# A change to a kernel

A Trainium2 kernel in Tile. Each change is traced through the code before it is run; then its result is given, and at the end why.

## The inputs

From the reference program:

~~~python
kernel_name = 'mk_adj_resnorm_d2_adj_256_42c066'
~~~

The reference program's inputs, by name, type and shape:

~~~text
x: float32 [16, 1024, 256]
adj: float32 [16, 1024, 1024]
L0_gnn_W: float32 [256, 256]
L0_gnn_a1: float32 [256]
L0_gnn_a2: float32 [256]
L0_gnn_g1: float32 [1024]
L0_gnn_b1: float32 [1024]
L0_gnn_g2: float32 [1024]
L0_gnn_b2: float32 [1024]
L0_gnn_g3: float32 [256]
L0_gnn_b3: float32 [256]
L1_gnn_W: float32 [4, 256, 256]
L1_gnn_w1: float32 [4, 256]
L1_gnn_b1: float32 [4]
L1_gnn_w2: float32 [4, 256]
L1_gnn_b2: float32 [4]
L1_gnn_alpha: float32 [4]
L1_gnn_bias: float32 [4, 256]
~~~

## The kernel

This version passes the check below. Parts that the changes do not touch are left out, as marked.

~~~python
from contextlib import ExitStack
import concourse.bass as bass
import concourse.tile as tile
from concourse import mybir
from concourse.masks import make_identity
from concourse._compat import with_exitstack
F32 = mybir.dt.float32
BF16 = mybir.dt.bfloat16
F32R = mybir.dt.float32r
FP16 = mybir.dt.float16
I32 = mybir.dt.int32
U32 = mybir.dt.uint32
# ... lines 13 to 16 left out
P = 128
# ... lines 18 to 22 left out
def kernel_body(
# ... lines 24 to 42 left out
    bias: bass.AP,
    out: bass.AP,
):
    nc = tc.nc
    B, N, F = x.shape
    H = W.shape[0]
    K = N // P
    C = F // P
    HALF = 512
    NH = N // HALF
    KH = HALF // P
    cpool = ctx.enter_context(tc.tile_pool(name="cpool", bufs=1))
# ... lines 55 to 60 left out
    s3 = cpool.tile([P, C], F32, name="s3")
# ... lines 62 to 91 left out
    QB, NB = 25, 5
# ... lines 93 to 113 left out
    with tc.tile_pool(name="ipool", bufs=1) as ipool:
# ... lines 115 to 149 left out
    def vectors1(wp, wbc):
        for fc in range(C):
            for s in range(2):
                for h in range(H):
                    prod = wp.tile([P, F], F32, tag="prod", name=f"wprod_{fc}_{s}_{h}", bufs=2)
                    nc.vector.tensor_tensor_reduce(
                        out=prod, in0=W1s[:, fc, h, :], in1=wbc[:, s, h, :], scale=1.0, scalar=0.0,
# ... lines 157 to 184 left out
    low = cpool.tile([P, K, 48], FP16, name="low")
# ... lines 186 to 190 left out
    t31 = cpool.tile([P, C], F32, name="t31")
    def constants1(wp):
# ... lines 193 to 195 left out
        for oc in range(C):
# ... lines 197 to 217 left out
        add = wp.tile([P, K, NB + 1], F32, name="add")
        pick = wp.tile([P, NB, QB], F32, name="pick")
        nc.vector.tensor_tensor(
            pick, ident[:, LO : LO + NB * QB].rearrange("p (q n) -> p n q", n=NB),
            bits.unsqueeze(1).to_broadcast([P, NB, QB]), ALU.mult,
        )
        nc.vector.tensor_reduce(add[:, 0, 0:NB], pick, AX.X, ALU.add)
# ... lines 225 to 230 left out
        last = wp.tile([P, K, 3], F32, name="last")
        nc.vector.tensor_tensor(
            last, rest.unsqueeze(1).to_broadcast([P, K, 3]),
            bits[:, 0 : 3 * K].rearrange("p (k q) -> p k q", q=3), ALU.mult,
        )
        nc.vector.tensor_reduce(add[:, :, NB], last, AX.X, ALU.add)
# ... lines 237 to 252 left out
        nc.vector.memset(low, 99.0)
# ... lines 254 to 269 left out
    def words_of(pc, rw, hf):
        for k in range(K):
            for q in range(KH):
                nc.tensor.matmul(
                    pc[:, k, q, :], rw[:, q, k * P : (k + 1) * P],
# ... lines 275 to 291 left out
    def parameters1():
        nc.sync.dma_start(bias1, bias.partition_broadcast(P))
# ... lines 294 to 300 left out
    with ExitStack() as l0:
        mpool = l0.enter_context(tc.tile_pool(name="mpool", bufs=3))
# ... lines 303 to 344 left out
        held = room()
# ... lines 346 to 349 left out
        with tc.tile_pool(name="apool", bufs=1) as apool, tc.tile_pool(
            name="aps", bufs=2, space=PSUM
        ) as aps, tc.tile_pool(name="aps_w", bufs=4, space=PSUM) as aps_w, tc.manual_schedule(
            engines=ORDERED
        ):
# ... lines 355 to 365 left out
            at = 0
# ... lines 367 to 369 left out
            ):
# ... lines 371 to 373 left out
                queue.dma_start(rows[not first][at : at + n, :], v.rearrange("(k p) -> k p", p=P))
                col[name] = (at, at + n)
                at += n
# ... lines 377 to 383 left out
            def turn(b, kk):
# ... lines 385 to 428 left out
            def finish(n):
# ... lines 430 to 439 left out
                for _ in range(CASTS.get(n, 1)):
# ... lines 441 to 470 left out
            turn(ORDER[0], 0)
            turn(ORDER[0], 1)
# ... lines 473 to 477 left out
            for n, (b, kk) in enumerate(items):
# ... lines 479 to 487 left out
                if n + 2 < len(items):
                    turn(*items[n + 2])
                if n == 5:
                    pv = aps.tile([P, P], F32, tag="aps", name="pv_1")
                    nc.tensor.transpose(pv, rows[1], ident)
                    nc.vector.tensor_copy(vecs[:, NA:at], pv[:, NA:at])
# ... lines 494 to 498 left out
        with tc.tile_pool(name="bpool", bufs=1) as bpool, tc.tile_pool(
            name="bps", bufs=2, space=PSUM
        ) as bps, tc.tile_pool(name="bps_t", bufs=2, space=PSUM) as bps_t, tc.tile_pool(
            name="bps_w", bufs=4, space=PSUM
        ) as bps_w, tc.manual_schedule(engines=ORDERED):
# ... lines 504 to 650 left out
                nc.vector.tensor_tensor(za, za, c1, ALU.mult)
                nc.vector.tensor_tensor(zb, s1_b, m2, ALU.mult)
                nc.vector.tensor_tensor(zb, zb, s1_b, ALU.mult)
                nc.vector.tensor_tensor(za, za, zb, ALU.add)
                nc.vector.tensor_reduce(res[:, 1], za, AX.X, ALU.add)
                return res
            def z_moments():
                t1 = small(qpool, "t1", [B])
                nc.vector.tensor_scalar(t1, p_mean, float(N), None, ALU.mult)
                t2 = small(qpool, "t2", [B])
                nc.vector.tensor_tensor(t2, p_mean, p_mean, ALU.mult)
                nc.vector.tensor_tensor(t2, t2, g_var, ALU.add)
                nc.vector.tensor_scalar(t2, t2, float(N), None, ALU.mult)
                return moments(
                    "zs", None,
                    t1.unsqueeze(1).to_broadcast([P, K, B]),
                    t2.unsqueeze(1).to_broadcast([P, K, B]),
                )
            for b in range(B):
                th = ths[b]
                ds = []
                for it in range(K):
                    d = bpool.tile([P, N], BF16, tag="d", name=f"d_{b}_{it}", bufs=2 * K)
                    if it < KV:
                        nc.vector.tensor_scalar(
                            d, th, ec[:, b, it : it + 1], 0.5, ALU.is_le, ALU.subtract
                        )
                    else:
                        nc.scalar.activation(
                            d, th, AF.Sign, bias=ec[:, b, it : it + 1], scale=-1.0
                        )
                    ds.append(d)
                if b == 0:
                    rest = small(qpool, "rest", [B, K])
                    for n, src in ((1, ec), (4, e2)):
                        nc.vector.tensor_copy(powers[:, :, :, n], src)
                        nc.vector.tensor_tensor(rest, src, powers[:, :, :, n], ALU.subtract)
                        nc.vector.tensor_copy(powers[:, :, :, n + 1], rest)
                        nc.vector.tensor_tensor(rest, rest, powers[:, :, :, n + 1], ALU.subtract)
                        nc.vector.tensor_copy(powers[:, :, :, n + 2], rest)
                    nc.vector.tensor_scalar(
                        powers[:, :, KV:, :], powers[:, :, KV:, :], 0.5, None, ALU.mult
                    )
                if b > 0:
                    compared(b - 1)
                if b == 1:
                    zs = z_moments()
                if b + 8 < B:
                    load_th(b + 8, nc.gpsimd)
                late.make(2 + (b % 2 == 0), True)
                if b == 2:
                    queries(0)
                    queries(1)
                pt = pts[b] = bps_t.tile([P, K, 8], F32, tag="t", name=f"pt2_{b}")
                for k in range(K):
                    for it in range(K):
                        nc.tensor.matmul(
                            pt[:, k, 0:7], ds[it][:, k * P : (k + 1) * P], powers[:, b, it, 0:7],
                            start=(it == 0), stop=(it == K - 1),
                        )
            assert late.n == LATE * K
            compared(B - 1)
        with tc.tile_pool(name="wk", bufs=1) as wk, tc.tile_pool(
            name="ps_a", bufs=6, space=PSUM
# ... lines 715 to 720 stand in the diff
            ems, es, sm, rd, hb, pds, rcs, sq = ({} for _ in range(8))
            def affine(t):
                if t < B * K:
                    b, k = divmod(t, K)
                    e = es[b, k] = wk.tile([P, N], F32, tag="e", name=f"e_{b}_{k}", bufs=4)
                    nc.scalar.activation(
                        e, ebs[b], AF.Identity, bias=c1[:, k, b : b + 1], scale=s1[:, k : k + 1]
                    )
            def leaky(t):
                if t < B * K:
                    e = es[divmod(t, K)]
                    nc.vector.scalar_tensor_tensor(e, e, SLOPE, e, ALU.mult, ALU.max)
            def exped(t):
                if t < B * K:
                    b, k = divmod(t, K)
                    e = es[b, k]
                    nc.scalar.activation(
                        e, e, AF.Exp, bias=v2[:, k : k + 1], scale=u2[:, k : k + 1]
                    )
            def masked(b, k):
                em = wk.tile([P, N], F32, tag="em", name=f"em_{b}_{k}", bufs=EM)
                nc.vector.tensor_tensor(em, es[b, k], mts[b][:, k, :], ALU.mult)
                ems[b, k] = em
            def summed(b, k):
                if k == 1:
                    sm[b] = wk.tile([P, N], F32, tag="sm", name=f"sm_{b}", bufs=2)
                    nc.vector.tensor_tensor(sm[b], es[b, 0], es[b, 1], ALU.add)
                elif k > 1:
                    nc.vector.tensor_tensor(sm[b], sm[b], es[b, k], ALU.add)
            def divisors(b):
                pds[b] = ps_s.tile([P, K], F32, tag="s", name=f"pd_{b}")
                for it in range(K):
                    nc.tensor.matmul(
                        pds[b][:, it : it + 1], sm[b][:, it * P : (it + 1) * P], ones[:, 0:1],
                        start=True, stop=True,
                    )
            def inverted(b):
                rcs[b] = wk.tile([P, K], F32, tag="rc", name=f"rc_{b}", bufs=2)
                nc.vector.reciprocal(rcs[b], pds[b])
            def spread(b):
                rd[b] = wk.tile([P, NH, K, P // 2], F32, tag="rd", name=f"rd_{b}", bufs=2)
                for hf in range(NH):
                    ps = ps_s.tile([P, HALF], F32, tag="s", name=f"prd_{b}_{hf}")
                    for k in range(KH):
                        nc.tensor.transpose(
                            ps[:, k * P : (k + 1) * P],
                            rcs[b][:, hf * KH + k : hf * KH + k + 1].to_broadcast([P, P]),
                            ident,
                        )
                    nc.scalar.copy(rd[b][:, hf], ps.rearrange("p (q k) -> p k q", k=K))
            acc = {}
            def aggregate(b, hf, k):
                for oc in range(C):
                    if k == 0:
                        acc[b, hf, oc] = ps_a.tile([P, K, P // 2], F32, tag="a", name=f"pa_{b}_{hf}_{oc}")
                    nc.tensor.matmul(
                        acc[b, hf, oc].rearrange("p k q -> p q k"),
                        wh[b][:, k, oc * P : (oc + 1) * P],
                        ems[b, k][:, hf * HALF : (hf + 1) * HALF].rearrange("p (q k) -> p q k", k=K),
                        start=(k == 0),
                        stop=(k == K - 1),
# ... lines 782 to 788 stand in the diff
                for oc in range(C):
                    nc.vector.tensor_tensor_reduce(
                        out=part[:, oc], in0=acc[b, hf, oc], in1=rd[b][:, hf], scale=1.0,
                        scalar=0.0, op0=ALU.mult, op1=ALU.add, accum_out=sums3[:, oc : oc + 1],
                    )
                nc.vector.tensor_scalar(mn3[:, n, :], sums3, -1.0 / HALF, None, ALU.mult)
                if hf == NH - 1:
                    nc.sync.dma_start(h_dram[b], hb[b])
            def squares(b, hf):
                part = hb[b].rearrange("p c (k q) -> p c k q", k=K)[:, :, :, hf * P // 2 : (hf + 1) * P // 2]
                n = b * NH + hf
                for oc in range(C):
                    dist = wk.tile([P, K, P // 2], BF16, tag="dist", name=f"dist_{b}_{hf}_{oc}", bufs=2)
                    nc.scalar.activation(
                        dist, part[:, oc], AF.Square, bias=mn3[:, n, oc : oc + 1], scale=1.0,
                        accum_out=sq3[:, n, oc : oc + 1],
                    )
            mts[1] = mask(mpool, 1, "mt0")
            for t in range(3):
                affine(t)
            rs = moments("rs2", sums[:, 0], sums[:, 1], sums[:, 2])
            nc.vector.tensor_tensor(
                rs, rs, sgn.unsqueeze(1).to_broadcast([P, 2, K]), ALU.mult
            )
            mv2 = small(qpool, "mv2", [2, K])
            for n, (of_z, of_r) in enumerate(((0.6, 0.8), (0.52, 0.96))):
                nc.vector.tensor_scalar(rs[:, n], rs[:, n], of_r / (B * N), None, ALU.mult)
                nc.vector.scalar_tensor_tensor(
                    mv2[:, n], zs[:, n], of_z / (B * N), rs[:, n], ALU.mult, ALU.add
                )
            var2 = small(qpool, "var2", [K])
            nc.vector.tensor_tensor(var2, mv2[:, 0], mv2[:, 0], ALU.mult)
            nc.vector.tensor_tensor(mv2[:, 1], mv2[:, 1], var2, ALU.subtract)
            inv_std(u2, mv2[:, 1], var2)
            for t in range(2):
                leaky(t)
            nc.vector.tensor_tensor(u2, u2, vec("g2"), ALU.mult)
            nc.vector.tensor_tensor(var2, mv2[:, 0], u2, ALU.mult)
            nc.vector.tensor_tensor(v2, vec("b2"), var2, ALU.subtract)
            exped(0)
            def ended(b, step):
                if not 0 <= b < B:
                    return
                if step == 0:
                    inverted(b)
                    spread(b)
                    aggregate(b, 1, K - 1)
                    if b + 2 < B:
                        load(b + 2)
                elif step == 1:
                    for hf in range(NH):
                        store(b, hf)
                else:
                    squares(b, step - 2)
            for b in range(B):
                for k in range(K):
                    t = b * K + k
                    exped(t + 1)
                    masked(b, k)
                    if k == 0:
                        ended(b - 1, 0)
                        if b + 2 < B:
                            mts[b + 2] = mask(mpool, b + 2, "mt0")
                        elif b + 2 == B:
                            rw = mpool.tile([P, K, N], BF16, tag="mt", name="rw_0")
                            nc.sync.dma_start(rw, adj16[0].rearrange("(p q) j -> p q j", q=K))
                    summed(b, k)
# ... lines 856 to 882 left out
            for hf in range(NH):
                pcs.append(ps_s.tile([P, K, KH, NB + 1], F32, tag="s", name=f"pc_0_{hf}"))
                words_of(pcs[hf], rw[:, hf * KH : (hf + 1) * KH], hf)
# ... lines 886 to 890 left out
            mv3 = wk.tile([P, C, 2], F32, name="mv3")
            var3 = wk.tile([P, C], F32, name="var3")
# ... lines 893 to 901 left out
            inv_std(s3, mv3[:, :, 1], var3)
            words_used(wt0.bitcast(I32), wl0)
            nc.vector.tensor_tensor(s3, s3, vec("g3"), ALU.mult)
            nc.vector.tensor_tensor(var3, mv3[:, :, 0], s3, ALU.mult)
            nc.vector.tensor_tensor(t3, vec("b3"), var3, ALU.subtract)
            nc.vector.tensor_scalar(t31, t3, 1.0, None, ALU.add)
    def dense(arm):
# ... lines 909 to 912 left out
        mpool = arm.enter_context(tc.tile_pool(name="mpool", bufs=2))
# ... lines 914 to 923 left out
        pk = arm.enter_context(tc.tile_pool(name="pk", bufs=1))
# ... lines 925 to 928 left out
        ps_s = arm.enter_context(tc.tile_pool(name="ps_s", bufs=2, space=PSUM))
        class Graph:
# ... lines 931 to 940 left out
            def elu(self, oc):
                hv = self.h[:, oc, :]
                hp = h2pool.tile([P, N], F32, tag="h", name=f"h2_{self.b}_{oc}")
                nc.sync.dma_start(hp, h_dram[self.b][:, oc])
                nc.scalar.copy(
                    hv.rearrange("p (q k) -> p q k", k=K),
                    hp.rearrange("p (k q) -> p q k", k=K),
                )
                m = pk.tile([P, N], F32, tag="hm", name=f"hm_{self.b}_{oc}", bufs=1)
                nc.scalar.activation(
                    m, hv, AF.Exp, bias=t3[:, oc : oc + 1], scale=s3[:, oc : oc + 1]
                )
                nc.vector.tensor_scalar(
                    hv, hv, s3[:, oc : oc + 1], t31[:, oc : oc + 1], ALU.mult, ALU.add
                )
                nc.vector.scalar_tensor_tensor(hv, m, 1.0, hv, ALU.min, ALU.max)
# ... lines 957 to 964 left out
            def residual(self, k):
# ... lines 966 to 971 left out
                xk = self.x[:, k, :]
                nc.vector.tensor_tensor(xk, pz, xk, ALU.add)
                st = pk.tile([P, 6], F32, tag="lst", name=f"lst_{nm}", bufs=4)
                nc.vector.bn_stats(st, xk)
                nc.vector.bn_aggr(self.mv[:, k, :], st)
            def norm(self):
                self.rs = pk.tile([P, 3, K], F32, tag="rs", name=f"rs_{self.b}", bufs=2)
                rs = self.rs
                inv_std(rs[:, 1, :], self.mv[:, :, 1], rs[:, 0, :])
                nc.vector.scalar_tensor_tensor(
                    rs[:, 2, :], self.mv[:, :, 0], -1.0, rs[:, 1, :], ALU.mult, ALU.mult
                )
            def scale(self, k):
                xk = self.x[:, k, :]
                nc.vector.tensor_scalar(
                    xk, xk, self.rs[:, 1, k : k + 1], self.rs[:, 2, k : k + 1], ALU.mult, ALU.add
                )
            def factors(self):
# ... lines 990 to 992 left out
                nc.vector.tensor_tensor(
                    self.f, self.f, self.rs[:, 1].unsqueeze(2).to_broadcast([P, K, 2 * H]), ALU.mult
# ... lines 995 to 1000 left out
                nc.scalar.activation(self.ce[:, 0], f2, AF.Exp, scale=SLOPE - 1.0)
# ... lines 1002 to 1005 left out
            def split(self, k):
# ... lines 1007 to 1009 left out
                xk = self.x[:, k, :]
                nc.scalar.copy(self.xs[:, k, 0, 0:F], xk)
                nc.vector.tensor_tensor(
                    self.xs[:, k, 1, 0:F], xk, self.xs[:, k, 0, 0:F].bitcast(F32), ALU.subtract
                )
            def total(self):
                b = self.b
                t = pk.tile([P, 4, F], F32, tag="hm", name=f"t_{b}", bufs=1)
# ... lines 1018 to 1063 left out
            def spread(self):
                e = pk.tile([P, H, K], F32, tag="e", name=f"e_{self.b}", bufs=2)
                nc.scalar.activation(
                    e, self.f[:, :, 0:H].rearrange("p k h -> p h k"), AF.Exp, scale=1.0 - SLOPE
# ... lines 1068 to 1089 left out
        class Slot:
# ... lines 1091 to 1094 left out
            def gather(self, ks):
# ... lines 1096 to 1112 left out
            def turn(self):
# ... lines 1114 to 1124 left out
        def epilogue(g, h, pair, pv):
# ... lines 1126 to 1133 left out
            nc.scalar.activation(m, v, AF.Exp, bias=neg1, scale=1.0)
# ... lines 1135 to 1149 left out
            rs = pk.tile([P, 3, 2], F32, tag="ors", name=f"ors_{nm}", bufs=2)
            inv_std(rs[:, 1, :], mv[:, :, 1], rs[:, 0, :])
            nc.vector.scalar_tensor_tensor(
                rs[:, 2, :], mv[:, :, 0], -1.0, rs[:, 1, :], ALU.mult, ALU.mult
            )
            for t in range(2):
                nc.vector.tensor_scalar(
                    acc[:, t], acc[:, t], rs[:, 1, t : t + 1], rs[:, 2, t : t + 1], ALU.mult, ALU.add
# ... lines 1158 to 1162 left out
        def side(g):
            steps = {n: [] for n in range(NS)}
            steps[1].append(g.load)
            for oc in range(C):
                steps[3 + oc].append(lambda oc=oc: g.elu(oc))
# ... lines 1168 to 1170 left out
            steps[13].append(g.norm)
            steps[13].append(g.factors)
            steps[13].append(g.spread)
            for k in range(K):
                steps[14 + k // 2].append(lambda k=k: g.scale(k))
            for k in range(K):
                steps[18 + k // 2].append(lambda k=k: g.split(k))
            steps[22].append(g.total)
# ... lines 1179 to 1202 left out
        last, pv, ready = None, None, None
        for u, (g, h, hf) in enumerate(units):
# ... lines 1205 to 1209 left out
            for t in range(KH):
                slot = Slot(g, h, hf * KH + t)
                slot.gather(range(0, KH))
                if last is not None:
                    last.mix()
                    last.turn()
                slot.gather(range(KH, K))
                if last is not None:
                    if last.it % 2 == 0:
                        pv = ps_v.tile([P, 2, F], F32, tag="v", name=f"pv_{last.nm}")
                    last.linear(pv)
# ... lines 1221 to 1228 left out
                for step in following.get(n, ()):
                    step()
                if last is not None and last.it % 2 == 1:
                    epilogue(last.g, last.h, last.it // 2, pv)
                last = slot
        last.mix()
        last.turn()
        last.linear(pv)
        epilogue(last.g, last.h, last.it // 2, pv)
    with ExitStack() as l1:
        xpool = l1.enter_context(tc.tile_pool(name="x1pool", bufs=4))
        hpool = l1.enter_context(tc.tile_pool(name="hpool", bufs=1))
        pk = l1.enter_context(tc.tile_pool(name="pk", bufs=1))
# ... lines 1242 to 1244 left out
        ps_s = l1.enter_context(tc.tile_pool(name="ps_s", bufs=2, space=PSUM))
        class Lists:
            def __init__(self, b):
                self.b, self.rw = b, {}
                if b == 0:
                    self.wt, self.wd, self.wl = wt0, wt0.bitcast(I32), wl0
            def load_rows(self, hf):
                self.rw[hf] = pk.tile([P, KH, N], BF16, tag="rw", name=f"rw_{self.b}_{hf}", bufs=2)
                nc.sync.dma_start(
                    self.rw[hf], adj16[self.b].rearrange("(p q) j -> p q j", q=K)[:, hf * KH : (hf + 1) * KH]
                )
            def words(self, hf):
                self.pc = ps_s.tile([P, K, KH, NB + 1], F32, tag="s", name=f"pc_{self.b}_{hf}")
                words_of(self.pc, self.rw[hf], hf)
# ... lines 1259 to 1265 left out
            def used(self):
                words_used(self.wd, self.wl)
            def places(self):
# ... lines 1269 to 1277 left out
            def placed(self):
# ... lines 1279 to 1285 left out
                nc.vector.tensor_copy(low[:, :, 0:NQ], pi)
            def low(self, part):
# ... lines 1288 to 1290 left out
                if part % 2 == 0:
                    self.B[hf] = pk.tile([P, KH * 6, 16, 8], FP16, tag="rw", name=f"B_{self.b}_{hf}", bufs=2)
                k0 = 2 * (part % 2)
                nc.vector.tensor_tensor(
                    self.B[hf][:, 6 * k0 : 6 * k0 + 12],
                    low[:, 2 * part : 2 * part + 2].rearrange("p k (g q) -> p (k g) q", q=8)
# ... lines 1297 to 1299 left out
            def high(self, part):
# ... lines 1301 to 1310 left out
            def higher(self):
# ... lines 1312 to 1321 left out
            def pick(self):
# ... lines 1323 to 1346 left out
            def summed(self):
# ... lines 1348 to 1358 left out
            def order(self):
# ... lines 1360 to 1378 left out
        for name, places in CHUNKS.items():
            for i, (q, level) in enumerate(places):
                OF[q].append((name, i))
        class Chunk:
            def __init__(self, g, name):
                self.g, self.nm, self.places = g, f"{g.b}_{name}", CHUNKS[name]
                self.n = len(self.places)
                self.big = str(self.n)
                self.u = K if name == "l" else self.places[0][0] // NB
            def fetch(self, i):
# ... lines 1389 to 1394 left out
                c = index(*self.places[i])
# ... lines 1396 to 1399 left out
            def weigh(self):
                n, xc, g = self.n, self.xc, self.g
                q0, q1 = self.places[0][0], self.places[-1][0]
                flat = xc.rearrange("p n w -> p (n w)")
                step = XW if q0 == q1 else XW + 1
                a = WB + q0
                wi = flat.bitcast(I32)[:, a : a + (n - 1) * step + 1 : step]
                mi = pk.tile([P, n, QB], I32, tag="mi" + self.big, name=f"mi_{self.nm}", bufs=1)
                nc.vector.tensor_tensor(
                    mi, wi.unsqueeze(2).to_broadcast([P, n, QB]),
                    ibits.unsqueeze(1).to_broadcast([P, n, QB]), ALU.bitwise_and,
                )
                yield
                w = self.w = pk.tile(
                    [P, n, H + 1, QB], F32, tag="w" + self.big, name=f"w_{self.nm}", bufs=3 if n == NB else 2
                )
                nc.scalar.copy(w[:, :, H, :], mi)
                A = g.A[self.u]
                if self.u == K:
                    nc.vector.memset(w[:, :, 0:H, QB - 1 : QB], 0.0)
                    nc.vector.tensor_tensor(
                        w[:, :, 0:H, 0 : 3 * K], A.unsqueeze(1).to_broadcast([P, n, H, 3 * K]),
                        xc[:, :, F1 : F1 + H].unsqueeze(3).to_broadcast([P, n, H, 3 * K]), ALU.mult,
                    )
                else:
                    nc.vector.tensor_tensor(
                        w[:, :, 0:H, :], A.rearrange("p h (n q) -> p n h q", n=NB),
                        xc[:, :, F1 : F1 + H].unsqueeze(3).to_broadcast([P, n, H, QB]), ALU.mult,
                    )
                yield
                nc.vector.tensor_tensor(
                    w[:, :, 0:H, :], w[:, :, 0:H, :],
                    xc[:, :, F1 + H : WB].unsqueeze(3).to_broadcast([P, n, H, QB]), ALU.max,
                )
                yield
                nc.vector.tensor_tensor(
                    w[:, :, 0:H, :], w[:, :, 0:H, :], mi.unsqueeze(2).to_broadcast([P, n, H, QB]), ALU.mult
                )
        class Graph:
            def __init__(self, b):
                self.b = b
                self.A, self.pz, self.m = {}, {}, {}
                self.l = Lists(b)
                self.c = {name: Chunk(self, name) for name in CHUNKS}
            def load_h(self):
                b = self.b
                self.h = hpool.tile([P, C, N], F32, tag="h", name=f"h_{b}")
                nc.sync.dma_start(self.h, h_dram[b])
            def load_x(self):
                b = self.b
                self.xf = xpool.tile([P, K, WB], F32, tag="x", name=f"x1_{b}")
                self.x = self.xf[:, :, 1:F1]
                nc.vector.memset(self.xf[:, :, 0:1], 1.0)
                nc.sync.dma_start(self.x, x[b].rearrange("(p k) f -> p k f", k=K))
            def rows(self, u):
                if u == K:
                    self.A[u] = pk.tile([P, H, 3 * K], F32, tag="Al", name=f"A_{self.b}_l", bufs=2)
                    nc.sync.dma_start(
                        self.A[u], v_dram[self.b].rearrange("h k q -> h (k q)").partition_broadcast(P)
                    )
                else:
                    self.A[u] = pk.tile([P, H, NB * QB], F32, tag="A", name=f"A_{self.b}_{u}", bufs=4)
                    nc.sync.dma_start(self.A[u], u_dram[self.b][u].partition_broadcast(P))
            def exps(self, oc, hf):
                hv = self.h[:, oc, hf * HALF : (hf + 1) * HALF]
                m = self.m[oc, hf] = pk.tile([P, HALF], F32, tag="hm", name=f"hm_{self.b}_{oc}_{hf}", bufs=2)
# ... lines 1466 to 1476 stand in the diff
                for oc in range(C):
                    nc.tensor.matmul(
                        pz[:, oc, :], self.h[:, oc, k * P : (k + 1) * P], IW[:, oc, :],
                        start=True, stop=True,
                    )
            def residual(self, k):
                if k == 0:
                    self.fs = pk.tile([P, K, C, 2 * H], F32, tag="fs", name=f"fs_{self.b}", bufs=2)
                    self.mv = pk.tile([P, 2, K], F32, tag="mv", name=f"mv_{self.b}", bufs=2)
                xk = self.x[:, k, 0:F]
                nc.vector.tensor_tensor_reduce(
                    out=xk, in0=self.pz[k][:, :, 0:P], in1=xk.rearrange("p (c f) -> p c f", c=C),
                    scale=1.0, scalar=0.0,
                    op0=ALU.add, op1=ALU.add, accum_out=self.mv[:, 0, k : k + 1],
                )
            def beside(self, k):
                nc.vector.tensor_copy(self.fs[:, k], self.pz[k][:, :, P:TW])
            def squares(self, k):
                d = pk.tile([P, F], BF16, tag="d", name=f"d_{self.b}_{k}", bufs=1)
                nc.scalar.activation(
                    d, self.x[:, k, 0:F], AF.Square, bias=self.mv[:, 0, k : k + 1], scale=-float(F),
                    accum_out=self.mv[:, 1, k : k + 1],
                )
            def spans(self):
                self.rs = pk.tile([P, 3, K], F32, tag="rs", name=f"rs_{self.b}", bufs=2)
                nc.vector.tensor_scalar(
                    self.rs[:, 0, :], self.mv[:, 1], 1.0 / F**3, EPS, ALU.mult, ALU.add
                )
                nc.gpsimd.tensor_tensor(
                    self.rs[:, 1, :], self.rs[:, 0, :], mhalf.to_broadcast([P, K]), ALU.pow
                )
            def norm(self):
                nc.vector.scalar_tensor_tensor(
                    self.rs[:, 2, :], self.mv[:, 0], -1.0 / F, self.rs[:, 1, :], ALU.mult, ALU.mult
# ... lines 1511 to 1516 stand in the diff
            def factors(self):
                b = self.b
                self.f = pk.tile([P, K, 2 * H], F32, tag="f", name=f"f_{b}", bufs=2)
                nc.vector.tensor_tensor(self.f, self.fs[:, :, 0], xs1[:, :, b], ALU.add)
                yield
                nc.vector.tensor_tensor(self.f, self.f, self.fs[:, :, 1], ALU.add)
                yield
                nc.vector.tensor_tensor(
                    self.f, self.f, self.rs[:, 1].unsqueeze(2).to_broadcast([P, K, 2 * H]), ALU.mult
                )
                yield
                nc.vector.tensor_tensor(
                    self.f, self.f, fb_bc.unsqueeze(1).to_broadcast([P, K, 2 * H]), ALU.add
                )
            def raised(self):
                b, f2 = self.b, self.f[:, :, H : 2 * H]
                nc.scalar.activation(self.xf[:, :, F1 : F1 + H], f2, AF.Exp)
                nc.scalar.activation(self.xf[:, :, F1 + H : WB], f2, AF.Exp, scale=SLOPE)
                self.e = pk.tile([P, K, H], F32, tag="e", name=f"e_{b}", bufs=2)
                nc.scalar.activation(self.e, self.f[:, :, 0:H], AF.Exp, scale=1.0 - SLOPE)
                self.e2 = pk.tile([P, H, K], F32, tag="e2", name=f"e2_{b}", bufs=2)
                nc.scalar.copy(self.e2, self.e.rearrange("p k h -> p h k"))
            def table(self):
                rows = xe_dram[self.b % 2][0:N, :]
                nc.sync.dma_start(
                    rows.rearrange("(k p) w -> p k w", p=P)[:, :, WB:XW], self.l.wt
                )
                nc.sync.dma_start(rows.rearrange("(p k) w -> p k w", k=K)[:, :, 0:WB], self.xf)
            def halve(self, part):
                if part == 0:
                    self.xs = pk.tile([P, 4, F], F32, tag="xs", name=f"xs_{self.b}", bufs=1)
                k = 4 * part
                nc.vector.tensor_tensor(
                    self.xs[:, 2 * part : 2 * part + 2], self.x[:, k : k + 2], self.x[:, k + 2 : k + 4], ALU.add
                )
            def total(self):
                px = self.px = ps_s.tile([1, F], F32, tag="s", name=f"pX_{self.b}")
                for k in range(4):
                    nc.tensor.matmul(px, ones[:, 0:1], self.xs[:, k], start=(k == 0), stop=(k == 3))
            def totalled(self):
                nc.scalar.mul(xr[self.b % 2][:, 1:F], self.px[:, 0 : F - 1], 1.0 / E1)
            def store_total(self):
                nc.sync.dma_start(xe_dram[self.b % 2][N + 1 : N + 2, :], xr[self.b % 2])
            def spread(self):
                self.pb = ps_s.tile([K * H, 2, P], F32, tag="s", name=f"pA_{self.b}")
                nc.tensor.transpose(self.pb[:, 0], self.e.rearrange("p k h -> p (k h)"), ident)
                nc.tensor.transpose(self.pb[:, 1], self.e2.rearrange("p h k -> p (h k)"), ident)
            def spreaded(self):
                n = NB * QB
                self.ar = pk.tile([K * H, P], F32, tag="ar", name=f"ar_{self.b}", bufs=2)
                nc.scalar.copy(
                    self.ar[:, 0:n].rearrange("p (n q) -> p q n", n=NB),
                    self.pb[:, 0, LO : LO + n].rearrange("p (q n) -> p q n", n=NB),
                )
                nc.scalar.copy(self.ar[:, n : n + LO], self.pb[:, 1, 0:LO])
                nc.scalar.copy(self.ar[:, n + LO : P], self.pb[:, 1, P - 1 : P])
            def store_rows(self):
                n = NB * QB
                nc.sync.dma_start(u_dram[self.b].rearrange("k h q -> (k h) q"), self.ar[:, 0:n])
                nc.sync.dma_start(v_dram[self.b].rearrange("h k q -> (h k) q"), self.ar[:, n:P])
            def gather(self, pu, q):
                for i, (name, k) in enumerate(OF[q]):
                    c = self.c[name]
# ... lines 1580 to 1583 left out
            def gather_last(self):
                self.pu = ps_s.tile([P, F], F32, tag="s", name=f"pul_{self.b}")
                self.gather(self.pu, NQ - 1)
# ... lines 1587 to 1603 left out
        class Unit:
# ... lines 1605 to 1609 left out
            def gather(self, n):
                f, new = self.first, {(0, 0): (0, 1), (0, 1): (2,), (1, 1): (3, 4)}.get((self.hp, n), ())
# ... lines 1612 to 1615 left out
                for i in new:
                    f.pu[i] = pu[:, i - new[0]]
                    f.pu[i, "sums"] = pu[:, :, 0]
                    self.g.gather(f.pu[i], NB * self.it + i)
# ... lines 1620 to 1625 left out
            def norm(self):
# ... lines 1627 to 1631 left out
            def turn(self):
# ... lines 1633 to 1660 left out
            def add(self):
                self.v2 = pk.tile([P, HP, F], F32, tag="v", name=f"v_{self.nm}", bufs=3)
                nc.vector.tensor_tensor(
                    self.v2, self.pv, self.g.x[:, self.it].unsqueeze(1).to_broadcast([P, HP, F]), ALU.add
                )
            def exps(self):
                self.m = pk.tile([P, HP, F], F32, tag="m", name=f"m_{self.nm}", bufs=2)
                nc.scalar.activation(self.m, self.v2, AF.Exp, bias=neg1, scale=1.0)
            def sum(self):
                g, it, nm, v = self.g, self.it, self.nm, self.v2
                if self.hp == 0:
                    g.acc = pk.tile([P, HP, F], F32, tag="acc", name=f"acc_{nm}", bufs=2)
                    nc.vector.scalar_tensor_tensor(g.acc, self.m, 1.0, v, ALU.min, ALU.max)
                    return
                nc.vector.scalar_tensor_tensor(v, self.m, 1.0, v, ALU.min, ALU.max)
                yield
                nc.vector.tensor_tensor(v, g.acc, v, ALU.add)
                yield
                o = self.o = pk.tile([P, F], F32, tag="o", name=f"o_{nm}", bufs=4)
                nc.vector.scalar_tensor_tensor(o, g.x[:, it, 0:F], float(H), v[:, 0], ALU.mult, ALU.add)
                yield
                self.mv = pk.tile([P, 2], F32, tag="omv", name=f"omv_{nm}", bufs=5)
                nc.vector.tensor_tensor_reduce(
                    out=o, in0=o, in1=v[:, 1], scale=1.0, scalar=0.0,
                    op0=ALU.add, op1=ALU.add, accum_out=self.mv[:, 0:1],
                )
            def squares(self):
                if self.hp == 1:
                    d = pk.tile([P, F], BF16, tag="d", name=f"do_{self.nm}", bufs=1)
                    nc.scalar.activation(
                        d, self.o, AF.Square, bias=self.mv[:, 0:1], scale=-float(F),
                        accum_out=self.mv[:, 1:2],
                    )
            def span(self):
                if self.hp == 1:
                    self.rs = pk.tile([P, 3], F32, tag="ors", name=f"ors_{self.nm}", bufs=4)
                    nc.vector.tensor_scalar(
                        self.rs[:, 2:3], self.mv[:, 0:1], -1.0 / F, None, ALU.mult
                    )
                    nc.vector.tensor_scalar(
                        self.rs[:, 0:1], self.mv[:, 1:2], 1.0 / F**3, H * H * EPS, ALU.mult, ALU.add
                    )
            def power(self):
                if self.hp == 1:
                    nc.gpsimd.tensor_tensor(self.rs[:, 1:2], self.rs[:, 0:1], mhalf, ALU.pow)
                    nc.gpsimd.tensor_tensor(
                        self.rs[:, 2:3], self.rs[:, 2:3], self.rs[:, 1:2], ALU.mult
                    )
            def close(self):
                if self.hp == 1:
                    nc.scalar.activation(
                        self.o, self.o, AF.Identity, bias=self.rs[:, 2:3], scale=self.rs[:, 1:2]
                    )
            def store(self):
                if self.hp == 1:
                    nc.sync.dma_start(out[self.g.b].rearrange("(p k) f -> p k f", k=K)[:, self.it, :], self.o)
        NU = K * (H // HP)
        EARLY = 48
        AT = {
            'lh': -31, ('rw', 0): -28, ('rw', 1): -27, ('words', 0): -26, ('words', 1): -24,
            'used': -23, 'places': -22, 'low': (-20, -18, -16, -14), 'high': (-19, -17, -15, -13),
            'higher': -14, 'pick': -12, 'summed': -11, 'order': -10, 'lx': -37, 'spans': -14,
            'norm': -13, 'factors': -14, 'raised': -12, 'scale': (-12, -11, -10, -10), 'table': -9, 'spread': -11,
            'total': -8, 'elu': (-29, -25, -24, -22),
# ... lines 1725 to 1750 stand in the diff
            def each(f, *n):
                return lambda: f(*n)
# ... lines 1753 to 1759 stand in the diff
                for hf in range(2):
                    loads[at["rw", hf]] += [each(lists.load_rows, hf)]
                    turned(at["words", hf], lists.words, lists.worded, hf)
                late_[at["used"]] += [lists.used]
            turned(at["places"], lists.places, lists.placed)
            for part in range(4):
                late_[at["low"][part]] += [each(lists.low, part)]
                late_[at["high"][part]] += [each(lists.high, part)]
            late_[at["higher"]] += [lists.higher]
            turned(at["pick"], lists.pick, lists.picked)
            late_[at["summed"]] += [lists.summed]
            turned(at["order"], lists.order, lists.indices)
            for n in range(2 * C):
                oc, hf = n % 2, n // 2
                after[at["elu"][n]] += [each(g.exps, oc, hf)]
                late_[at["elu"][n] + 1] += [each(g.elu, oc, hf)]
            loads[at["lx"]] += [g.load_x]
            for k in range(K):
                turned(at["turn"][k], g.turn, g.residual, k)
                freed[at["turn"][k] + 1] += [each(g.beside, k)]
                after[at["turn"][k] + 1] += [each(g.squares, k)]
            freed[at["spans"]] += [g.spans]
            freed[at["norm"]] += [g.norm]
            late_[at["factors"]] += [g.factors]
            after[at["raised"]] += [g.raised]
            for k in range(K):
                after[at["scale"][k // 2]] += [each(g.scale, k)]
            after[at["table"]] += [g.table]
            turned(at["spread"], g.spread, g.spreaded)
            after[at["spread"] + 1] += [g.store_rows]
            for part in range(2):
                late_[at["scale"][2 * part + 1] + 1] += [each(g.halve, part)]
            turned(at["total"], g.total, g.totalled)
            after[at["total"] + 1] += [g.store_total]
            fetch, weigh = (FETCH, WEIGH) if g.b else (FETCH0, WEIGH0)
            for name, c in g.c.items():
                for i, n in enumerate(fetch[name]):
                    after[n] += [each(c.fetch, i)]
                after[weigh[name] - 4] += [each(g.rows, c.u)]
                late[weigh[name]] += [c.weigh]
            turned(at["gather"], g.gather_last, g.gathered)
            turned(at["turn last"], g.turn_last, g.turned_last)
            return freed, first, after, late, early, loads
        graphs = [Graph(b) for b in range(B)]
        units = []
        for g in graphs:
            for it in range(K):
                for hp in range(H // HP):
                    units.append(Unit(g, it, hp, units[-1] if hp else None))
                    if hp == 0:
                        units[-1].first = units[-1]
        sides = [side(g) for g in graphs]
        def do(n, *steps):
            if 0 <= n < len(units):
                for step in steps:
                    getattr(units[n], step)()
        def of(part, n):
            return [sides[g.b][part].get(n - NU * g.b, ()) for g in reversed(graphs)]
        def in_turn(steps):
            for step in steps:
                parts = step()
                if parts is not None:
                    yield from parts
                yield
# ... lines 1824 to 1831 left out
        def at(n, *steps):
            return [getattr(units[n], step) for step in steps] if 0 <= n < len(units) else []
        with tc.manual_schedule():
            for n in range(-EARLY, len(units) + 13):
                do(n - 10, "power")
                do(n - 3, "turn", "turned")
# ... lines 1838 to 1841 left out
                do(n - 1, "norm")
# ... lines 1843 to 1846 left out
                if 0 <= n < len(units):
                    units[n].gather(0)
                stand(1, n)
                if 0 <= n < len(units):
                    units[n].gather(1)
                woven(at(n - 7, "sum"), *of(3, n), *of(4, n), at(n - 9, "span"))
# ... lines 1853 to 1894 left out
~~~

## The check

Each version is built for the chip and then run in the instruction-level simulator with its race detector on. The run must end, and the outputs must be finite and agree with the reference within bounds. A version can fail by a data race, a semaphore race, a deadlock, NaN or inf, wrong values, a read of memory that it has not written, or a refusal by the build. The simulator fills memory that was never written with NaN and refuses most reads of bytes that still belong to an earlier tile. Tile gives a tile its slot at its first write; tiles of one tag take their slots in the order in which the code first writes them, while other ready work may be reordered; a deadlock over slots is found when the kernel is built.

## Change 1, to the kernel above

~~~diff
--- before.py
+++ after.py
@@ -715,6 +715,7 @@
         ) as ps_a, tc.tile_pool(name="ps_s", bufs=2, space=PSUM) as ps_s, tc.manual_schedule(
             engines=ORDERED
         ):
+            hbs = [wk.tile([P, C, N], F32, tag="hb", name=f"hb_{b}", bufs=2) for b in range(2)]
             mn3 = wk.tile([P, B * NH, C], F32, name="mn3")
             sq3 = wk.tile([P, B * NH, C], F32, name="sq3")
             EM = 8
@@ -782,7 +783,7 @@
                     )
             def store(b, hf):
                 if hf == 0:
-                    hb[b] = wk.tile([P, C, N], F32, tag="hb", name=f"hb_{b}", bufs=2)
+                    hb[b] = hbs[b] if b < 2 else wk.tile([P, C, N], F32, tag="hb", name=f"hb_{b}", bufs=2)
                 part = hb[b].rearrange("p c (k q) -> p c k q", k=K)[:, :, :, hf * P // 2 : (hf + 1) * P // 2]
                 n = b * NH + hf
                 sums3 = wk.tile([P, C], F32, tag="sums3", name=f"sums3_{b}_{hf}", bufs=2)
@@ -1466,11 +1467,16 @@
                 nc.scalar.activation(
                     m, hv, AF.Exp, bias=t3[:, oc : oc + 1], scale=s3[:, oc : oc + 1]
                 )
-                nc.scalar.activation(
-                    hv, hv, AF.Identity, bias=t31[:, oc : oc + 1], scale=s3[:, oc : oc + 1]
-                )
+                if self.b:
+                    nc.scalar.activation(
+                        hv, hv, AF.Identity, bias=t31[:, oc : oc + 1], scale=s3[:, oc : oc + 1]
+                    )
             def elu(self, oc, hf):
                 hv = self.h[:, oc, hf * HALF : (hf + 1) * HALF]
+                if self.b == 0:
+                    nc.vector.tensor_scalar(
+                        hv, hv, s3[:, oc : oc + 1], t31[:, oc : oc + 1], ALU.mult, ALU.add
+                    )
                 nc.vector.scalar_tensor_tensor(hv, self.m[oc, hf], 1.0, hv, ALU.min, ALU.max)
             def turn(self, k):
                 pz = self.pz[k] = ps_s.tile([P, C, TW], F32, tag="s", name=f"pz_{self.b}_{k}")
@@ -1511,6 +1517,11 @@
                 )
             def scale(self, k):
                 xk = self.x[:, k, 0:F]
+                if self.b == 0 and k % 4 > 1:
+                    nc.vector.tensor_scalar(
+                        xk, xk, self.rs[:, 1, k : k + 1], self.rs[:, 2, k : k + 1], ALU.mult, ALU.add
+                    )
+                    return
                 nc.scalar.activation(
                     xk, xk, AF.Identity, bias=self.rs[:, 2, k : k + 1], scale=self.rs[:, 1, k : k + 1]
                 )
@@ -1725,26 +1736,27 @@
             'turn': (-23, -22, -21, -20, -19, -18, -17, -16), 'gather': -1, 'turn last': 2,
         }
         AT0 = {
-            'lh': -30, 'places': -30, 'low': (-26, -25, -24, -23), 'high': (-28, -28, -26, -26),
-            'higher': -23, 'pick': -23, 'summed': -22, 'order': -21, 'lx': -30, 'spans': -21,
-            'norm': -20, 'factors': -20, 'raised': -20, 'scale': (-20, -20, -20, -20), 'table': -20, 'spread': -20,
-            'total': -18, 'elu': (-29, -29, -28, -28),
-            'turn': (-28, -28, -27, -27, -26, -26, -25, -25), 'gather': -11, 'turn last': 0,
+            'lh': -30, 'places': -30, 'low': (-26, -25, -24, -24), 'high': (-26, -26, -25, -25),
+            'higher': -24, 'pick': -23, 'summed': -22, 'order': -21, 'lx': -30, 'spans': -23,
+            'norm': -23, 'factors': -23, 'raised': -22, 'scale': (-22, -22, -22, -22), 'table': -22, 'spread': -22,
+            'total': -20, 'elu': (-29, -29, -28, -28),
+            'turn': (-29, -29, -29, -29, -28, -28, -28, -28), 'gather': -11, 'turn last': 0,
         }
         AT1 = {
             'lh': -40, ('rw', 0): -38, ('rw', 1): -35, ('words', 0): -33, ('words', 1): -31,
-            'used': -30, 'places': -28, 'low': (-17, -16, -15, -14), 'high': (-17, -16, -15, -14),
-            'higher': -13, 'pick': -13, 'summed': -12, 'order': -11, 'lx': -45, 'spans': -17,
-            'norm': -16, 'factors': -16, 'raised': -16, 'scale': (-15, -15, -14, -14), 'table': -11, 'spread': -13,
-            'total': -12, 'elu': (-35, -35, -34, -34),
+            'used': -30, 'places': -27, 'low': (-20, -19, -18, -17), 'high': (-20, -19, -18, -17),
+            'higher': -16, 'pick': -16, 'summed': -15, 'order': -14, 'lx': -44, 'spans': -27,
+            'norm': -26, 'factors': -26, 'raised': -25, 'scale': (-15, -15, -14, -14), 'table': -11, 'spread': -13,
+            'total': -12, 'elu': (-36, -35, -34, -34),
             'turn': (-33, -32, -32, -31, -30, -30, -29, -29), 'gather': -1, 'turn last': 2,
         }
+        AT2 = {**AT, ('rw', 0): -30, ('rw', 1): -29}
         FETCH = {u: (2 * u - 6,) * 3 + (2 * u - 5,) * 2 for u in range(K)}
         FETCH['l'] = (-5,) * 3
         WEIGH = {u: 2 * u - 2 for u in range(1, K)}
         WEIGH.update({'l': -3, 0: -3})
-        FETCH0 = {**FETCH, 'l': (-17,) * 3, 0: (-16,) * 5, 1: (-15,) * 5, 2: (-14,) * 5}
-        WEIGH0 = {**WEIGH, 'l': -12, 0: -10}
+        FETCH0 = {**FETCH, 'l': (-17,) * 3, 0: (-16,) * 5, 1: (-10,) * 5, 2: (-9,) * 5}
+        WEIGH0 = {**WEIGH, 'l': -12, 0: -11}
         def side(g):
             freed, first, after, late, early, loads = ({n: [] for n in range(-EARLY, NU)} for _ in range(6))
             lists = g.l
@@ -1753,7 +1765,7 @@
             def turned(n, f, then, *args):
                 first[n] += [each(f, *args)]
                 freed[n + 1] += [each(then, *args)]
-            at = {0: AT0, 1: AT1}.get(g.b, AT)
+            at = {0: AT0, 1: AT1, 2: AT2}.get(g.b, AT)
             late_ = early if g.b > 1 else freed
             loads[at["lh"]] += [g.load_h]
             if g.b:
~~~

### Trace

1. Hunks in order.
- Pool `wk`: `hbs` makes the two tag "hb" tiles (bufs=2) for b=0,1 up front.
- `store`: `hb[b] = hbs[b] if b < 2 else wk.tile(...)`, same tag, shape and count.
- `exps`/`elu`: for b=0 the affine step on `hv` moves from ScalarE in `exps` to VectorE in `elu`.
- `scale`: for b=0, k in {2,3,6,7}, the affine step moves to VectorE.
- `AT0`: new ticks, among them `turn` from (-28,-28,-27,-27,-26,-26,-25,-25) to (-29 four times, -28 four times). `elu` stays (-29,-29,-28,-28).
- `AT1`, `AT2`, `FETCH0`, `WEIGH0`: new ticks.
- `side`: picks `AT2` for b=2.

2. `hbs`. A tile takes its slot at its first write, so the early `wk.tile` calls hold nothing yet. The first writes are still in `store(0, 0)`, `store(1, 0)`, then `store(2, 0)`, which takes the slot of hb_0 once `nc.sync.dma_start(h_dram[0], hb[0])` has read it. The order within the tag is 0, 1, 2 as before. Closed.

3. `scale` on VectorE. Operands: `xk` is an SBUF F32 [P, F] slice, and the two scalars are [P, 1] columns of `self.rs`, both F32. The arithmetic is x*rs1 + rs2, the same as Identity with scale and bias. The Trainium skill's VectorE page allows two [P, 1] scalars of one dtype. rs[:, 1] comes from `spans` and rs[:, 2] from `norm`, both at freed[-23], before the scales at after[-22]. Closed by those ticks.

4. `elu` on VectorE. `hv*s3 + t31`, then `max(min(m,1), hv)`. `m` must come from unscaled `hv`: `exps` is in after[-29] and `elu` in freed[-28], so the activation reads `hv` first, and the VectorE write follows by dependency. The values are those of the old form, since t31 = t3 + 1 and `exps` uses t3. The step itself is sound.

5. Where does `turn` stand against `elu` for b=0? `turn(k)` has `nc.tensor.matmul(pz[:, oc, :], self.h[:, oc, k * P : (k + 1) * P], ...)`. It is placed by `turned(at["turn"][k], g.turn, g.residual, k)`, that is first[n], with `residual` in freed[n+1].
- Old: elu for (oc 0, hf 0) and (oc 1, hf 0) in freed[-28], turns 0 and 1 in first[-28]. The old kernel is correct only if freed precedes first within a tick. The hf 1 elus were in freed[-27], and turn 4 in first[-26].
- New: turns 0 to 3 in first[-29], one whole tick before freed[-28]. Turns 4 to 7 are in first[-28], before the hf 1 elus in freed[-27].
`late_ = early if g.b > 1 else freed` gives freed for b=0, so `late_[at["elu"][n] + 1]` really is freed[-28]. The order of the parts within a tick cannot rescue this, since the ticks themselves differ.

6. One check on part order: `raised` sits in after[-22] and `spread`, which reads `self.e`, in first[-22]. The old table had both at -20 too, so for these ticks after must run before first (the deciding lines are left out). That does not touch step 5: after[-29] holds only `exps`, which for b=0 no longer writes `hv`. Turns 0 to 3 therefore read the raw, unnormalised h. By values alone that would be wrong.

7. Slots for the four turns. `pz = self.pz[k] = ps_s.tile([P, C, TW], F32, tag="s", ...)`, and `ps_s` here has bufs=2. In tick -29 the code writes pz_0_0, pz_0_1, pz_0_2, pz_0_3. Tiles 0 and 1 take both slots, if free. Tile 2's first matmul needs the slot of pz_0_0. Its readers are `residual(0)` and `beside(0)`, both in freed[-28], on VectorE. The old table had at most two turns in a tick, so both slots were freed before the next two turns. Four in a row need not fail by themselves: PE may sit and wait while VectorE goes on to freed[-28]. The question is what VectorE has before `residual(0)`.

8. VectorE in freed[-28]. `side` appends the elu steps (loop over 2*C) before the turn loop, so the list holds elu(0,0), elu(1,0), then residual(0), beside(0), residual(1), and so on. The region is `with tc.manual_schedule():` with no engine list, unlike the earlier ones with `engines=ORDERED`, so each engine is taken to keep the code's order.
elu(0,0) writes `self.h[:, 0, 0:512]`. Turns 0 to 3 were traced earlier and read columns k*128 to (k+1)*128 for k = 0..3, exactly 0:512 of both oc. The write must therefore wait for the matmuls of turns 2 and 3.
- Turn 2 on PE waits for the slot of pz_0_0.
- That slot waits for residual(0) on VectorE.
- residual(0) stands behind elu(0,0) on VectorE.
- elu(0,0) waits for turn 2's read of h columns 256:384.
The cycle is closed. Before the change the elu writes came first and the turns depended on them, so there was no write-after-read edge back.

9. Can something open the cycle? The old `exps` wrote `hv` on ScalarE; for b=0 the write is now the first VectorE instruction of `elu`, which only keeps the edge on VectorE. Even if only the final max were there, it writes the same `hv`. The bodies of `stand` and the freed call are left out; steps 5 and 8 rest on the tick lists, and no printed line moves freed[-28] into tick -29.

10. Second group: turns 4 to 7 in first[-28], residuals 4 to 7 in freed[-27] after the hf 1 elus, the same shape of cycle for columns 512:1024.

11. Other tables. `AT1`: elu -36,-35,-34,-34 gives freed[-35], -34, -33, -33. Turns start at -33 and need hf 0 only until turn 4 at -30, with at most two turns per tick. spans at -27 follows the last squares at after[-28]. `AT2`: rows at -30/-29, words stay at -26/-24; only load times move. `AT0`: halve in freed[-21], total in first[-20]; low, high, higher at -24, pick at -23 stay in order as far as printed. `FETCH0` 'l' at -17 follows table at -22. `weigh` l at -12 and 0 at -11 follow their fetches.

12. Weighing. Two faults come from one mismatch, `turn` at -29/-28 with `elu` left at -29..-28: stale h read by the projection (wrong values), and a slot cycle PE–VectorE over tag "s". The cycle is met first, at scheduling, since a deadlock over slots is found when the kernel is built. Only if VectorE could take residual(0) ahead of elu(0,0) would the wrong values surface instead. The forecast is a deadlock.

Verdict before the run: it deadlocks (chance of passing: 4 in 100).

### Result

The version deadlocked.

~~~text
DeadlockException: Deadlock detected!
Tile hm_0_0_1_5752 (needed by I-5753, InstActivation from kernel.py::1467) is waiting for a slot of tag 'hm' of pool 'pk' (bufs=2); all of that tag's slots are held by hm_0_0_0_5722, hm_0_1_0_5724.
Tile pz_0_2_5732 (needed by I-5733, InstMatmult from kernel.py::1484) is waiting for a slot of tag 's' of pool 'ps_s' (bufs=2); all of that tag's slots are held by pz_0_0_5726, pz_0_1_5729.
Tile h_1_5817 (needed by I-5818, InstDMACopy from kernel.py::1448) is waiting for a slot of tag 'h' of pool 'hpool' (bufs=1); all of that tag's slots are held by h_0_5710.
If the tiles on a line above must be live at the same time, raise bufs= for their tag or give some of them another tag.
  line 1902, in kernel: with _tile.TileContext(nc) as tc:
~~~

## Trying a fix

Steps 7 to 10 found it: the message's second line, `pz_0_2` waiting behind `pz_0_0` and `pz_0_1`, is that cycle; the `hm` and `h_1` lines wait downstream. `AT0` must put each half's `elu` before its turns: `elu` one tick earlier, with its load ahead.

~~~diff
--- before.py
+++ after.py
@@ -1737,8 +1737,8 @@
         }
         AT0 = {
-            'lh': -30, 'places': -30, 'low': (-26, -25, -24, -24), 'high': (-26, -26, -25, -25),
+            'lh': -31, 'places': -30, 'low': (-26, -25, -24, -24), 'high': (-26, -26, -25, -25),
             'higher': -24, 'pick': -23, 'summed': -22, 'order': -21, 'lx': -30, 'spans': -23,
             'norm': -23, 'factors': -23, 'raised': -22, 'scale': (-22, -22, -22, -22), 'table': -22, 'spread': -22,
-            'total': -20, 'elu': (-29, -29, -28, -28),
+            'total': -20, 'elu': (-30, -30, -29, -29),
             'turn': (-29, -29, -29, -29, -28, -28, -28, -28), 'gather': -11, 'turn last': 0,
         }
~~~

The `elu` writes move to freed[-29] and freed[-28], ahead of turns 0 to 3 and 4 to 7 provided freed precedes first, as the old table requires. VectorE then reaches `residual(0)` and `beside(0)` without waiting for turn 2, so two `pz` slots rotate. `hm` still holds two tiles per half. The remaining risk is another slot order hidden in left-out lines around the earlier ticks. A pass is likely. Chance of passing: 87 in 100.

The patched version passed the check.

The pass bears out that `elu` one tick earlier opens the cycle, and that freed precedes first, which the printed lines do not show. The patch cures the fault: each half of h is written before its turns. It keeps the four turns in a tick and only moves `elu` and the load earlier. The load's move was not tested alone, and the patched version was not run on a chip. By the same reading, moving the turns to -28 and -27 is another place to mend; it was not run.

## Why change 1 failed

The rule, from code and message: on an engine that keeps the code's order, an instruction ahead of the one that frees a slot must not wait for the tile that needs that slot. The message lists slots only; the write-after-read edge is read from the code.

Before the change, the old `AT0` protected these lines: turn 0 at -28 stood in the tick of its elu's freed[-28], behind it, and turn 4 at -26 came after freed[-27].

On a chip. The build stops while the instructions are being ordered, so no program exists and nothing reaches a chip.

The trace in hindsight. Step 8 decided it, and steps 7 and 10 hold with it, though the second group was not reached in the failing run. Step 2 leaves out a reader: `squares(0, hf)` also reads hb_0, on ScalarE, so the slot is free for hb_2 only after those activations as well as the DMA. That is not part of this fault.

Step 8's reading that VectorE keeps the code's order rested on a default of `tc.manual_schedule()` that is not printed. The deadlock bears it out here, since otherwise `residual(0)` and `beside(0)` could have freed the slot. The part order in steps 5 and 6 was inferred from the old table, as the lines of the loop are left out. The failing run fits after before first: hm_0_0_0 and hm_0_1_0 are numbered before pz_0_0.

Step 5's second fault, turns that read h before its elu, comes from the same mismatch; its wrong values were never run, since the build stopped first. The patched version lacks it: elu stands at freed[-29] with turn 0 at first[-29], then at freed[-28] with turn 4 at first[-28].

To carry over. When a change moves ticks in a hand-ordered schedule, compare each consumer's tick with that of the in-place writer of its operand, and count how many tiles of one tag are first written before the instruction that frees the first. A writer ahead of that freeing instruction on the same engine, where that engine keeps the code's order, closes a cycle if it must wait for a read by an instruction whose output tile can get its slot only from that freeing instruction or a later one on that engine.
